# A change to a kernel

A Trainium2 kernel in raw Bass. Each change is traced through the code before it is run; then its result is given, and at the end why.

## The inputs

From the reference program:

~~~python
kernel_name = 'mk_lm_tower_d1_tok_ids1024_r4_c0cdb6'
~~~

The reference program's inputs, by name, type and shape:

~~~text
x: int32 [4, 1024]
L0_tok_coeff_weight: float32 [50257, 4]
L0_tok_base_embed_weight: float32 [4, 256]
L0_tok_lang_bias: float32 [4, 256]
L0_attn_Wv: float32 [256, 256]
L0_attn_bv: float32 [256]
L0_attn_Wo: float32 [256, 256]
L0_attn_bo: float32 [256]
L0_ffn_moe_router: float32 [256, 8]
L0_ffn_moe_w13: float32 [8, 256, 1024]
L0_ffn_moe_w2: float32 [8, 512, 256]
~~~

## The kernel

This version passes the check below. Parts that the changes do not touch are left out, as marked.

~~~python
from contextlib import ExitStack
import concourse.bass as bass
from concourse import mybir
F32 = mybir.dt.float32
BF16 = mybir.dt.bfloat16
F16 = mybir.dt.float16
I32 = mybir.dt.int32
U32 = mybir.dt.uint32
ALU = mybir.AluOpType
ACT = mybir.ActivationFunctionType
X = mybir.AxisListType.X
ds = bass.ds
P = 128
NBATCH, S, D = 4, 1024, 256
T = NBATCH * S
NT = T // P
KT = S // P
H = 16
# ... lines 19 to 21 left out
E, FF = 8, 512
# ... lines 23 to 30 left out
ETILES = 2 * T // P + E
ECOLS = ETILES + 2
USUAL = ETILES - 4
SAFE = 40.0
PAIRS_EARLY = 5
XW = D + 2
FREE = 2
# ... lines 38 to 58 left out
def weights_phase(nc, g, ins, sem, tmp):
    PS = g.PS
    base_s, lb_s, cst_s = tmp("base_s", [NB, D]), tmp("lb_s", [NB, D]), tmp("cst_s", [NB, D])
    bt, bc, msum = tmp("bt", [NB, D]), tmp("bc", [NB, D]), tmp("msum", [NB, 2])
    wvT_s = tmp("wvT_s", [P, 2, D])
# ... lines 64 to 70 left out
    mod_i, mod_sel = tmp("mod_i", [P, P], I32), tmp("mod_sel", [P, P])
# ... lines 72 to 74 left out
    dve_step, pe_step = sem("w_dve_step"), sem("w_pe_step")
# ... lines 76 to 78 left out
    dve_out = sem("w_dve_out")
    with nc.Block() as block:
        @block.sync
        def _(sp):
# ... lines 83 to 92 left out
            sp.wait_ge(dve_out, BC)
# ... lines 94 to 96 left out
        def _(pool):
            step = Chain(pool, pool_step)
            pool.wait_ge(x_in, 16)
            for t in range(NT):
                pool.indirect_dma_start(g.cw[:, t, :], None, ins["coeff"],
                                        bass.IndirectOffsetOnAxis(g.xi[:, t:t + 1].bitcast(U32), 0)).then_inc(gathered, 16)
                if t == 0:
                    step(pool.memset(g.ident[:], 0.0))
                    step(pool.affine_select(g.ident[:], g.ident[:], [[-1, P]], ALU.not_equal, 1.0, 0, 1))
                    step(pool.tensor_copy(g.identb[:], g.ident[:]))
                    step(pool.tensor_copy(g.identh[:], g.ident[:]))
                    step(pool.memset(head_mask[:], 1.0))
                    step(pool.affine_select(head_mask[:], head_mask[:], [[P, 2], [-DK, H]], ALU.is_ge, 0.0, 0, 1))
                    step(pool.affine_select(head_mask[:], head_mask[:], [[-P, 2], [DK, H]], ALU.is_ge, 0.0, DK - 1, -1))
                    step(pool.iota(mod_i[:], [[1, P]], P, -1))
                    step(pool.memset(g.resid[:], 0.0))
                    step(pool.memset(g.kr[:], 0.0))
                    ones_at = g.kr[0:H].rearrange("p (h r) -> p h r", h=H)[:, :, 0:NSPLIT * NA]
                    ones_at = ones_at.rearrange("p h (s n) -> p h s n", n=NA)[:, :, :, NB]
                    step(pool.affine_select(ones_at, ones_at, [[-1, H], [0, NSPLIT]], ALU.not_equal, 1.0, 0, 1))
                    pool.iota(g.iota_p[:], [[0, 1]], 0, 1).then_inc(const_ready, 1)
            pool.wait_ge(gathered, 16 * NT)
        @block.vector
        def _(dve):
            link = Chain(dve, dve_step)
            def give(instruction):
                instruction.then_inc(dve_out, 1)
# ... lines 124 to 126 left out
            link(dve.tensor_tensor(base_s[:], base_s[:], lb_s[:], ALU.add))
            link(dve.tensor_scalar(cst_s[:], cst_s[:], 0.1, None, ALU.mult))
            link(dve.scalar_tensor_tensor(bt[:], base_s[:], float(D) ** 0.5, cst_s[:], ALU.mult, ALU.add))
            link(dve.reduce_sum(msum[:, 0:1], bt[:], X))
            link(dve.tensor_scalar(msum[:, 1:2], msum[:, 0:1], -1.0 / D, None, ALU.mult))
            give(dve.tensor_scalar(bc[:], bt[:], msum[:, 1:2], None, ALU.add))
            dve.wait_ge(pe_step, 1)
            give(dve.tensor_copy(bcT[:], PS[:, 0, 0:2 * NB].rearrange("p (c n) -> p c n", c=2)))
            dve.wait_ge(dve_out, BCT)
            link(dve.tensor_copy(bcT_wide[:], bcT[:].unsqueeze(3).to_broadcast([P, 2, NB, P])))
            dve.wait_ge(pe_step, 2)
            dve.tensor_copy(m5T[:, :, NB:NA], bv_s[:].unsqueeze(2))
            give(dve.tensor_copy(m5T[:, :, 0:NB], PS[:, 1, 0:2 * NB].rearrange("p (c n) -> p c n", c=2)))
            dve.wait_ge(dve_out, M5T)
# ... lines 141 to 150 left out
            give(last)
# ... lines 152 to 155 left out
            give(dve.tensor_scalar(mod_sel[:], mod_i[:], 0.0, None, ALU.is_equal))
            link(dve.tensor_scalar(g.iota_p[:], g.iota_p[:], PART - 1, None, ALU.bitwise_and))
            link(dve.tensor_copy(g.part_r[:], g.iota_p[:]))
            for col, first in ((0, 3 * NA), (1, 5 * NA)):
                dve.tensor_scalar(g.part_c[:, col:col + 1], g.part_r[:], float(first), -1.0, ALU.is_ge, ALU.mult)
            dve.wait_ge(pe_step, 3)
            dve.tensor_scalar(g.vb[:], PS[:, 3, 0:NB * NB], 1.0 / D, None, ALU.mult)
            dve.wait_ge(pe_step, 4)
# ... lines 164 to 166 left out
            link(dve.scalar_tensor_tensor(kres[:], k1[:], g.part_c[0:PART, 0:1], k_rows, ALU.mult, ALU.add))
            link(dve.tensor_copy(k2[:], kres[:]))
            link(dve.scalar_tensor_tensor(g.krb[0:PART, :], k2[:], g.part_c[0:PART, 1:2], kres[:], ALU.mult, ALU.add))
            dve.wait_ge(pe_step, 5)
# ... lines 171 to 178 left out
            give(dve.tensor_copy(bias_wide[:], m_rep[:, :, NB:NA].to_broadcast([P, H, NR])))
        @block.tensor
        def _(pe):
            pe.wait_ge(const_ready, 1)
            pe.wait_ge(dve_out, BC)
            for c in range(2):
                last = pe.transpose(PS[:, 0, NB * c:NB * c + NB], bc[:, P * c:P * c + P], g.ident[0:NB, 0:NB])
            last.then_inc(pe_step, 1)
            pe.wait_ge(dve_out, BCT)
# ... lines 188 to 192 left out
            last.then_inc(pe_step, 1)
# ... lines 194 to 198 left out
            last.then_inc(pe_step, 1)
            pe.wait_ge(dve_out, KMOV)
# ... lines 201 to 206 left out
            last.then_inc(pe_step, 1)
            pe.wait_ge(dve_out, MMASK)
# ... lines 209 to 211 left out
            last.then_inc(pe_step, 1)
            pe.wait_ge(dve_out, MREP)
# ... lines 214 to 218 left out
def pair_products(pe, g, ks, bank, paired):
    for i, k in enumerate(ks):
        for c in range(2):
            pe.matmul(g.PS[:, bank + i, 0:D], g.m_blk[:, c, 2 * k:2 * k + 2].rearrange("p h j n -> p (h j n)"),
                      g.woT_s[:, c, :], start=c == 0, stop=c == 1)
        for c in range(2):
            last = pe.matmul(g.PS[:, bank + i, D:2 * D], g.bias_wide[:, 2 * k:2 * k + 2].rearrange("p h r -> p (h r)"),
                             g.woT_s[:, c, :], start=c == 0, stop=c == 1)
        last.then_inc(paired, 1)
def copy_pairs(act, g, ks, bank, paired, copied):
    for i, k in enumerate(ks):
        act.wait_ge(paired, i + 1)
        act.copy(g.pair[:, k, :], g.PS[:, bank + i, :]).then_inc(copied, 1)
def tokens_phase(nc, g, sem, tmp):
    PS = g.PS
# ... lines 234 to 241 left out
    dve_step, dve_out, act_step, pe_step = sem("t_dve_step"), sem("t_dve_out"), sem("t_act_step"), sem("t_pe_step")
# ... lines 243 to 246 left out
    UT = NT // 8
# ... lines 248 to 250 left out
    with nc.Block() as block:
# ... lines 252 to 259 left out
        def _(dve):
            link = Chain(dve, dve_step)
            def give(instruction):
                instruction.then_inc(dve_out, 1)
            link(dve.tensor_reduce(tmax[:], g.cw[:], X, ALU.max))
            give(dve.tensor_tensor(g.cw[:], g.cw[:], tmax[:].unsqueeze(2).to_broadcast([P, NT, NB]), ALU.subtract))
            def own_times_a(n):
                dve.wait_ge(u_mm, n + 1)
                tiles = slice(UT * n, UT * n + UT)
                dve.tensor_tensor(u_a[:, tiles], PS[:, 4 + n % 4, 0:UT * H * NA].rearrange("p (t h n) -> p t h n", t=UT, n=NA),
                                  g.xtok[:, tiles, XR0:XC0].unsqueeze(2).to_broadcast([P, UT, H, NA]), ALU.mult).then_inc(u_times_a, 1)
            dve.wait_ge(act_step, 1)
            link(dve.reduce_sum(csum[:], g.cw[:], X))
# ... lines 273 to 279 left out
            link(dve.reduce_sum(var[:], qv, X))
            give(dve.tensor_scalar(var[:], var[:], 0.0, EPS, ALU.max, ALU.add))
# ... lines 282 to 285 left out
            give(dve.memset(g.xtok[:, :, XR0 + NB:XC0], 1.0))
            dve.wait_ge(dve_out, XTOK)
            xa = g.xtok[:, :, XR0:XC0]
            link(dve.tensor_copy(a_part[:, 0], xa))
            link(dve.tensor_tensor(a_res[:, 0], xa, a_part[:, 0], ALU.subtract))
            link(dve.tensor_copy(a_part[:, 1], a_res[:, 0]))
            link(dve.tensor_tensor(a_res[:, 1], a_res[:, 0], a_part[:, 1], ALU.subtract))
# ... lines 293 to 297 left out
            give(dve.tensor_copy(ak_rep[:], ak_one[:].unsqueeze(2).to_broadcast([P, NT, 4, PART])))
# ... lines 299 to 310 left out
            link(dve.reduce_sum(diag[:].rearrange("p t h -> p (t h)"), u_a.rearrange("p t h n -> p (t h) n"), X))
            give(dve.tensor_reduce(dmax[:], diag[:].rearrange("p t h -> p h t"), X, ALU.max))
            dve.wait_ge(pe_step, 1)
            link(dve.tensor_reduce(gmax[:, 0:1], PS[0:H, 0, 0:P], X, ALU.max))
            give(dve.tensor_scalar(gmax[:, 1:2], gmax[:, 0:1], -1.0, None, ALU.mult))
            dve.wait_ge(dve_out, GMAX)
            link(dve.tensor_copy(shift_p[:, 0:1], gmax[:, 1:2]))
            link(dve.tensor_tensor(shift_r[:, 0:1], gmax[:, 1:2], shift_p[:, 0:1], ALU.subtract))
            link(dve.tensor_copy(shift_p[:, 1:2], shift_r[:, 0:1]))
            link(dve.tensor_tensor(shift_r[:, 1:2], shift_r[:, 0:1], shift_p[:, 1:2], ALU.subtract))
# ... lines 321 to 323 left out
            dve.wait_ge(pe_step, 2)
            link(dve.tensor_reduce(gall[:, 0:1], PS[0:1, 1, 0:H], X, ALU.max))
            link(dve.tensor_scalar(gall[:, 1:2], gall[:, 0:1], SAFE, None, ALU.is_le))
            link(dve.tensor_scalar(gall[:, 0:1], gall[:, 1:2], -1.0, 1.0, ALU.mult, ALU.add))
            give(dve.tensor_copy(g.flag[:], gall[:, 0:1]))
        @block.scalar
        def _(act):
            act.wait_ge(dve_out, SUBMAX)
            act.activation(g.cw[:], g.cw[:], ACT.Exp).then_inc(act_step, 1)
            act.activation(gall[0:1, 0:1], g.ident[0:1, 0:1], ACT.Sqrt)
            act.wait_ge(dve_out, VAR)
            act.activation(rstd[:], var[:], ACT.Sqrt).then_inc(act_step, 1)
            copy_pairs(act, g, range(PAIRS_EARLY, KT), 4, paired, pairs_copied)
            for n in range(1, 8, 2):
                act.wait_ge(xT_mm, n + 1)
                act.copy(g.xT[:, 512 * n:512 * n + 512], PS[0:XROWS, n, :]).then_inc(xT_copied[1], 1)
            for n in range(1, 4, 2):
                act.wait_ge(ak_mm, n + 1)
                act.copy(g.ak[:, S * n:S * n + S], PS[:, n, :].bitcast(BF16)).then_inc(ak_copied[1], 1)
        @block.gpsimd
        def _(pool):
            step = Chain(pool, pool_step)
            pool.memset(g.xq[:], 1.0).then_inc(xq_ready, 1)
            pool.memset(g.va[:], 0.0).then_inc(va_zeroed, 1)
            step(pool.memset(g.fold_sel[:], 0.0))
            picks = g.fold_sel[:].rearrange("p (c s r) -> p c s r", c=2, s=4)
# ... lines 350 to 356 stand in the diff
            step(pool.tensor_copy(g.iota_h[:], g.iota_i[:]))
            pairs = g.iota_i[:, 0:2 * KT].rearrange("p (k t) -> p k t", k=2)
            step(pool.iota(pairs, [[1, 2], [2 * P, KT]], 1, 2))
            step(pool.tensor_copy(g.pair_no[:], pairs))
        @block.tensor
        def _(pe):
            def own_scores(n):
# ... lines 364 to 373 left out
            pe.wait_ge(dve_out, XTOK)
            for t in range(NT):
                if t == 16:
                    pe.wait_ge(pairs_copied, KT - PAIRS_EARLY)
                last = pe.transpose(PS[0:XROWS, t // 4, P * (t % 4):P * (t % 4) + P], g.xtok[:, t, :], g.ident[:])
                if t % 4 == 3:
                    last.then_inc(xT_mm, 1)
            pe.wait_ge(dve_out, AKREP)
            for b in range(NBATCH):
                pe.wait_ge(xT_copied[b % 2], b // 2 + 1)
                for t in range(KT):
                    last = pe.transpose(PS[:, b, :].bitcast(BF16)[:, P * t:P * t + P],
                                        ak_rep[:, KT * b + t].rearrange("p k r -> p (k r)"), g.identb[:])
# ... lines 387 to 389 left out
            pe.wait_ge(dve_out, DMAX)
            pe.wait_ge(ak_copied[0], 2)
            pe.wait_ge(ak_copied[1], 2)
            pe.transpose(PS[0:H, 0, 0:P], dmax[:], g.ident[:]).then_inc(pe_step, 1)
            pe.wait_ge(dve_out, GMAX)
            pe.transpose(PS[0:1, 1, 0:H], gmax[:, 0:1], g.ident[0:H, 0:H]).then_inc(pe_step, 1)
def row_maxima_phase(nc, g, sem, tmp):
    PS = g.PS
    xTr, xtile = tmp("xTr", [P, T]), tmp("xtile", [XROWS, 2, P])
# ... lines 399 to 402 left out
    turned, taken = sem("rm_turned"), sem("rm_taken")
    with nc.Block() as block:
        @block.sync
        def _(sp):
            needed = sp.value_load(g.flag[0:1, 0:1], min_val=0, max_val=1)
            with sp.If(needed > 0):
                sp.wait_ge(zeroed, 2)
                for k in range(4):
                    sp.dma_start(xTr[32 * k:32 * k + NA, :], g.xT[XR0:XC0, 0:T]).then_inc(replicated, 16)
                sp.wait_ge(replicated, 64)
        @block.vector
        def _(dve):
            needed = dve.value_load(g.flag[0:1, 0:1], min_val=0, max_val=1)
            with dve.If(needed > 0):
                dve.sem_inc(u_copied, FREE)
                dve.sem_inc(maxed, FREE)
# ... lines 419 to 421 left out
                with dve.Fori(0, NBATCH) as b:
                    with dve.Fori(0, KT) as q:
                        t = b * KT + q
                        dve.wait_ge(u_mm, t + FREE)
                        dve.tensor_copy(xtile[:, 0, :], g.xT[:, ds(t * P, P)]).then_inc(tile_in, 1)
                        dve.wait_ge(u_mm, t + 1 + FREE)
                        dve.wait_ge(scored, t * H + FREE)
                        for k in range(4):
                            r = slice(32 * k, 32 * k + 32)
                            last = dve.tensor_copy(u_s[r, :, k, :], PS[r, 0, :].rearrange("p (h q) -> p h q", h=HG))
                        last.then_inc(u_copied, 1)
                        for h in range(H):
                            dve.wait_ge(scored, t * H + h + 1 + FREE)
                            m = 2 + 2 * (h % 2)
                            dve.tensor_reduce(rmax[:, ds(t, 1), h], PS[:, m:m + 2, :].rearrange("p b k -> p (b k)").unsqueeze(1), X, ALU.max).then_inc(maxed, 1)
                dve.wait_ge(maxed, NT * H + FREE)
# ... lines 438 to 441 left out
                for n in range(8):
                    dve.wait_ge(turned, n + 1)
                    at, shift = slice(512 * n, 512 * n + 512), PS[0:H, n, :]
                    link(dve.tensor_copy(part[:, 0], shift))
                    link(dve.tensor_tensor(rest[:, 0], shift, part[:, 0], ALU.subtract))
                    link(dve.tensor_copy(part[:, 1], rest[:, 0]))
                    link(dve.tensor_tensor(rest[:, 1], rest[:, 0], part[:, 1], ALU.subtract))
# ... lines 449 to 452 left out
        def _(pe):
            needed = pe.value_load(g.flag[0:1, 0:1], min_val=0, max_val=1)
            with pe.If(needed > 0):
                pe.sem_inc(u_mm, FREE)
                pe.sem_inc(scored, FREE)
                pe.wait_ge(replicated, 64)
                with pe.Fori(0, NBATCH) as b:
                    with pe.Fori(0, KT) as q:
                        t = b * KT + q
                        pe.wait_ge(tile_in, t + 1)
                        pe.wait_ge(u_copied, t + FREE)
# ... lines 464 to 467 left out
                        pe.wait_ge(u_copied, t + 1 + FREE)
                        for h in range(H):
                            m = 2 + 2 * (h % 2)
                            pe.wait_ge(maxed, t * H + max(h - 1, 0) + FREE)
                            for c in range(2):
                                last = pe.matmul(PS[:, m + c, :], u_s[:, h // 4, h % 4, :],
                                                 xTr[:, ds(b * S + c * 512, 512)], start=True, stop=True)
                            last.then_inc(scored, 1)
                pe.wait_ge(negated, 1)
                for n in range(8):
                    for i in range(4):
                        last = pe.transpose(PS[0:H, n, P * i:P * i + P], g.xtok[:, 4 * n + i, 0:H], g.ident[:])
                    last.then_inc(turned, 1)
def attention_phase(nc, g, sem, tmp):
    PS = g.PS
# ... lines 483 to 496 left out
    with nc.Block() as block:
        @block.tensor
        def _(pe):
# ... lines 500 to 508 left out
            def scores(u):
                if u >= BUFS:
                    pe.wait_ge(exp_done, u - BUFS + 1)
                for i, item in enumerate(unit_items(u)):
# ... lines 513 to 515 left out
                    r, k0 = slice(32 * slot, 32 * slot + 32), S * (grp // HG) + P * kt
# ... lines 517 to 572 left out
        def _(dve):
            def query_features(grp, half):
# ... lines 575 to 578 left out
                dve.scalar_tensor_tensor(ures[:], u1[:], g.part_c[:, 0:1], PS[:, UB, :], ALU.mult, ALU.add).then_inc(u_read, 1)
# ... lines 580 to 584 left out
                dve.scalar_tensor_tensor(qf[:, grp % 2, 512 * half:512 * half + 512], u2[:], g.part_c[:, 1:2], ures[:],
                                         ALU.mult, ALU.add).then_inc(qf_ready, 1)
# ... lines 587 to 611 left out
def residual_phase(nc, g, out, sem, tmp):
    PS = g.PS
    stats, mean_d = tmp("stats", [P, NT, 6]), tmp("mean_d", [P, NT])
    zT_mm, zT_copied = sem("zT_mm"), [sem("zT_copied_act"), sem("zT_copied_dve")]
    def copy_blocks(copy, eng, i):
        for b in range(NBATCH):
            eng.wait_ge(zT_mm, b + 1)
            for jp in range(2):
                r = NR * i + 32 * jp
                src = PS[32 * i:32 * i + 32, 2 * (b % 2):2 * (b % 2) + 2, :].rearrange("p c (k q r) -> p (c k) q r", k=4, q=2)
                last = copy(g.z_blk[r:r + 32, KT * b:KT * b + KT, NR * i:NR * i + NR], src[:, :, jp, :])
# ... lines 623 to 625 left out
    out_rows = out[0:T].rearrange("(t p) d -> p t d", p=P)
    with nc.Block() as block:
# ... lines 628 to 634 left out
        def _(pe):
            for t in range(NT):
# ... lines 637 to 640 left out
                last = pe.transpose(PS[0:NR, 2 * (b % 2) + k // 4, P * (k % 4):P * (k % 4) + P],
                                    g.z[:, b, 2 * k:2 * k + 2].rearrange("p h j n -> p (h j n)"), g.ident[:])
                if k == KT - 1:
                    last.then_inc(zT_mm, 1)
            for t in range(NT):
# ... lines 646 to 650 left out
                pe.matmul(PS[:, bank, 0:D], g.xT[:, P * t:P * t + P], g.resid[:], start=True, stop=False)
                pe.matmul(PS[:, bank, 0:D], g.z_blk[:, t, :], g.pair[:, k, 0:D], start=False, stop=True).then_inc(h_mm, 1)
        @block.scalar
        def _(act):
            copy_blocks(act.copy, act, 0)
        @block.vector
        def _(dve):
            link = Chain(dve, dve_step)
            copy_blocks(dve.tensor_copy, dve, 1)
            for t in range(NT):
                dve.wait_ge(h_mm, t + 1)
                dve.tensor_tensor(g.h1[:, t, :], PS[:, 4 + t % 4, 0:D], g.pair[:, t % KT, D:2 * D], ALU.add).then_inc(h_copied, 1)
# ... lines 663 to 668 left out
            dve.tensor_tensor(g.mean[:], stats[:, :, 1], stats[:, :, 4], ALU.add)
            dve.tensor_tensor(g.var[:], stats[:, :, 2], stats[:, :, 5], ALU.add)
            link(dve.tensor_tensor(mean_d[:], stats[:, :, 1], stats[:, :, 4], ALU.subtract))
            dve.tensor_scalar(g.mean[:], g.mean[:], -0.5, None, ALU.mult)
            dve.tensor_scalar(g.var[:], g.var[:], 1.0 / D, None, ALU.mult)
            link(dve.tensor_tensor(mean_d[:], mean_d[:], mean_d[:], ALU.mult))
            link(dve.tensor_scalar(mean_d[:], mean_d[:], 0.25, EPS, ALU.mult, ALU.add))
            dve.tensor_tensor(g.var[:], g.var[:], mean_d[:], ALU.add)
def routing_phase(nc, g, router, w13, w2, sem, tmp):
    PS = g.PS
    XB, WB = 4, 4
    xn, x_parts, xnT = tmp("xn", [P, XB, D]), tmp("x_parts", [P, 2, XB, 2, D], F16), tmp("xnT", [P, 2, 2, P])
    w_raw = tmp("w_raw", [P, WB, 2 * FF])
# ... lines 682 to 686 left out
    tiles_i, tiles = tmp("tiles_i", [P, E], I32), tmp("tiles", [P, E])
    first, shift = [tmp(f"first{i}", [P, E]) for i in range(4)], tmp("shift", [P, E])
    pos, pos_i, pos_r, pos_j = (tmp("pos", [P, 2, NT]), tmp("pos_i", [P, 2, 2, NT], I32), tmp("pos_r", [P, 2, NT]),
                                tmp("pos_j", [P, 2, NT]))
    HB = 8
    hot_r, hot_j = tmp("hot_r", [P, HB, P], F16), tmp("hot_j", [P, HB, ECOLS], F16)
    idx = tmp("idx", [P, 2, ECOLS], I32)
    idx_f, filled, te_f = tmp("idx_f", [P, 2, ECOLS]), tmp("filled", [P, NBATCH, ECOLS]), tmp("te_f", [P, 2, ECOLS])
    xn_ready, hi_ready, lo_ready = sem("xn_ready"), sem("hi_ready"), sem("lo_ready")
    xn_turned, xnT_copied, l_mm, rt_in = sem("xn_turned"), sem("xnT_copied"), sem("l_mm"), sem("rt_in")
    w_in, w_hi, w_lo = [sem(f"w_in{k}") for k in range(WB)], sem("w_hi"), sem("w_lo")
    x_stored = [sem("x_stored0"), sem("x_stored1")]
# ... lines 699 to 705 stand in the diff
            pieces.append((w13[e, P * c:P * c + P, :], g.w13_p[:, 0, c, e, :], g.w13_p[:, 1, c, e, :], None))
        pieces.append((w2[e].rearrange("(c p) d -> p c d", p=P), g.w2_p[:, 0, :, e, :], g.w2_p[:, 1, :, e, :], 4))
    def raw(n):
        piece = w_raw[:, n % WB, :]
        return piece.rearrange("p (c d) -> p c d", c=4) if pieces[n][3] else piece
    with nc.Block() as block:
        @block.sync
        def _(sp):
            sp.dma_start(rt_s[:], router.rearrange("(c p) e -> p c e", p=P)).then_inc(rt_in, 16)
            loaded = 0
            for q in range(NT // XB + 1):
# ... lines 717 to 722 left out
                if q < NT // XB:
                    sp.wait_ge(hi_ready, XB * q + XB)
                    sp.wait_ge(lo_ready, XB * q + XB)
                    sp.dma_start(g.xrows.rearrange("(t p) d -> p t d", p=P)[:, XB * q:XB * q + XB, 0:D],
                                 x_parts[:, q % 2].rearrange("p t c d -> p t (c d)").bitcast(I32)).then_inc(x_stored[q % 2], 16)
            sp.wait_ge(dve_out, WEIGHTS)
            sp.dma_start(g.xrows.rearrange("(t p) d -> p t d", p=P)[:, :, D:XW],
                         g.wgt[:].bitcast(I32)).then_inc(wgt_stored, 16)
# ... lines 731 to 734 left out
        def _(pool):
            for n in range(len(pieces)):
                pool.wait_ge(w_hi, n + 1)
                pool.tensor_tensor(pieces[n][2], raw(n), pieces[n][1], ALU.subtract).then_inc(w_lo, 1)
        @block.scalar
        def _(act):
            def weights(n):
                act.wait_ge(w_in[n % WB], 16 * (n // WB + 1))
                act.copy(pieces[n][1], raw(n)).then_inc(w_hi, 1)
            def turned_copy(t):
# ... lines 745 to 747 left out
                act.copy(xnT[:, t % 2].rearrange("p c q -> p (c q)"), PS[:, t % 2, 0:2 * P]).then_inc(xnT_copied, 1)
            act.activation(rstd[:], g.var[:], ACT.Sqrt).then_inc(act_step, 1)
            for t in range(NT):
# ... lines 751 to 754 left out
                act.copy(x_parts[:, q % 2, t % XB, 0, :], xn[:, t % XB, :]).then_inc(hi_ready, 1)
# ... lines 756 to 760 left out
            act.wait_ge(dve_out, TOPDIFF)
# ... lines 762 to 765 left out
        def _(pe):
# ... lines 767 to 772 left out
            for t in range(NT):
                pe.wait_ge(xn_ready, t + 1)
                if t >= 2:
                    pe.wait_ge(xnT_copied, t - 1)
                for c in range(2):
                    last = pe.transpose(PS[:, t % 2, P * c:P * c + P], xn[:, t % XB, P * c:P * c + P], g.ident[:])
                last.then_inc(xn_turned, 1)
                if t >= 1:
                    logit(t - 1)
            logit(NT - 1)
# ... lines 783 to 788 stand in the diff
                pe.matmul(PS[:, 2, ECOLS * b:ECOLS * b + ECOLS], hot_r[:, n % HB, :], hot_j[:, n % HB, :],
                          start=n % (2 * KT) == 0, stop=n % (2 * KT) == 2 * KT - 1).then_inc(hot_used, 1)
        @block.vector
        def _(dve):
            link = Chain(dve, dve_step)
            def give(instruction):
                instruction.then_inc(dve_out, 1)
            def low_part(t):
                dve.wait_ge(hi_ready, t + 1)
                parts = x_parts[:, t // XB % 2, t % XB]
                dve.tensor_tensor(parts[:, 1, :], xn[:, t % XB, :], parts[:, 0, :], ALU.subtract).then_inc(lo_ready, 1)
# ... lines 800 to 803 left out
            for t in range(NT):
# ... lines 805 to 807 left out
                dve.tensor_scalar(xn[:, t % XB, :], g.h1[:, t, :], rstd[:, t:t + 1], g.mean[:, t:t + 1],
                                  ALU.mult, ALU.add).then_inc(xn_ready, 1)
# ... lines 810 to 818 left out
            give(dve.tensor_tensor(g.wgt[:, :, 0], top[:, :, 1], top[:, :, 0], ALU.subtract))
# ... lines 820 to 827 left out
            link(dve.tensor_tensor(chosen[:], picked[:, 0].rearrange("p t e -> p e t"),
                                   picked[:, 1].rearrange("p t e -> p e t"), ALU.add))
            src, step = chosen, 1
            while step < NT:
                dst = count[(step.bit_length() - 1) % 2]
                dve.tensor_copy(dst[:, :, 0:step], src[:, :, 0:step])
                link(dve.tensor_tensor(dst[:, :, step:], src[:, :, step:], src[:, :, 0:NT - step], ALU.add))
                src, step = dst, 2 * step
            give(dve.tensor_copy(tiles[:], src[:, :, NT - 1]))
            dve.tensor_tensor(place[:], src[:], chosen[:], ALU.subtract)
            dve.wait_ge(act_step, 2)
            link(dve.tensor_scalar(g.wgt[:, :, 0], g.wgt[:, :, 1], 1.0, None, ALU.add))
            link(dve.reciprocal(g.wgt[:, :, 0], g.wgt[:, :, 0]))
            link(dve.tensor_tensor(g.wgt[:, :, 1], g.wgt[:, :, 1], g.wgt[:, :, 0], ALU.mult))
            give(dve.tensor_tensor(g.wgt[:, :, 1], g.wgt[:, :, 1], g.wgt[:, :, 0], ALU.subtract))
            dve.wait_ge(pe_step, 1)
            link(dve.tensor_scalar(shift[:], PS[:, 1, 0:E], float(P - 1), None, ALU.add))
            link(dve.tensor_copy(tiles_i[:], shift[:]))
            link(dve.tensor_scalar(tiles_i[:], tiles_i[:], 7, None, ALU.logical_shift_right))
            link(dve.tensor_copy(tiles[:], tiles_i[:]))
            src = tiles
            for i, step in enumerate((1, 2, 4)):
                dve.tensor_copy(first[i][:, 0:step], src[:, 0:step])
                link(dve.tensor_tensor(first[i][:, step:], src[:, step:], src[:, 0:E - step], ALU.add))
                src = first[i]
            link(dve.tensor_tensor(first[3][:], src[:], tiles[:], ALU.subtract))
            link(dve.scalar_tensor_tensor(shift[:], first[3][:], float(P), PS[:, 0, 0:E], ALU.mult, ALU.add))
            link(dve.tensor_tensor(place[:], place[:], shift[:].unsqueeze(2).to_broadcast([P, E, NT]), ALU.add))
            for k in range(2):
                last = dve.tensor_tensor(prod[:, k], picked[:, k], place[:].rearrange("p e t -> p t e"), ALU.mult)
            link(last)
            link(dve.reduce_sum(pos[:], prod[:], X))
            link(dve.tensor_copy(pos_i[:, 0], pos[:]))
# ... lines 861 to 866 stand in the diff
                    dve.wait_ge(hot_used, n - HB + 1)
                dve.tensor_scalar(hot_r[:, n % HB, :], g.iota_h[:], pos_r[:, k, t:t + 1], None, ALU.is_equal)
                dve.tensor_scalar(hot_j[:, n % HB, :], g.iota_h[:, 0:ECOLS], pos_j[:, k, t:t + 1], g.pair_no[:, k, t % KT:t % KT + 1],
                                  ALU.is_equal, ALU.mult).then_inc(hot_ready, 1)
            link(dve.memset(te_f[:, 0, :], 0.0))
            for e in range(1, E):
# ... lines 873 to 878 stand in the diff
            dve.wait_ge(hot_used, 2 * NT)
            slot = PS[:, 2, 0:NBATCH * ECOLS].rearrange("p (b j) -> p b j", b=NBATCH)
            for b in range(NBATCH):
                last = dve.tensor_scalar(filled[:, b, :], slot[:, b, :], 0.0, float(2 * S * b - 4 * T - 1), ALU.is_gt, ALU.mult)
            link(last)
            link(dve.tensor_tensor(filled[:], filled[:], slot, ALU.add))
            link(dve.reduce_sum(idx_f[:, 0, :], filled[:].rearrange("p b j -> p j b"), X))
            link(dve.tensor_scalar(idx_f[:, 0, :], idx_f[:, 0, :], float(4 * T), None, ALU.add))
            link(dve.tensor_copy(idx[:, 0], idx_f[:, 0, :]))
            dve.tensor_scalar(idx[:, 1], idx[:, 0], 1, None, ALU.bitwise_and)
# ... lines 889 to 903 stand in the diff
    hidT_ready, y_mm, y_copied, y_free = sem("hidT_ready"), sem("y_mm"), sem("y_copied"), sem("y_free")
    hid_step, weighed = sem("hid_step"), sem("weighed")
    XB, HTB, YB = 0, 5, (6, 7)
    def up_bank(k):
        return 1 + 2 * k
    def steps(eng, body, end):
        more = eng.value_load(g.more[0:1, 0:1], min_val=0, max_val=1)
        with eng.Fori(0, USUAL // 2) as i:
            body(i)
        with eng.If(more > 0):
            with eng.Fori(USUAL // 2, ETILES // 2) as i:
                body(i)
            end(ETILES)
        with eng.If(more < 1):
            end(USUAL)
    with nc.Block() as block:
        @block.sync
        def _(sp):
            sp.sem_inc(y_free, FREE + 1)
            def relay(i):
                for k in range(2):
                    sp.wait_ge(y_out[k], i * 16 + 16)
                    sp.sem_inc(y_free, 1)
            def end(tiles):
                pass
            steps(sp, relay, end)
        @block.gpsimd
        def _(pool):
            def gather(j):
# ... lines 933 to 976 stand in the diff
                pe.wait_ge(xs_in[k], arrived)
                if copied is not None:
                    pe.wait_ge(x_copied, copied)
                for c in range(4):
                    last = pe.transpose(PS[:, XB, :].bitcast(F16)[:, P * c:P * c + P], xs[:, k, P * c:P * c + P], g.identh[:])
                last.then_inc(x_turned, 1)
            def up(k, e, copied, free):
                pe.wait_ge(x_copied, copied)
                pe.wait_ge(hid_ready, free)
                for half in range(2):
                    terms = [(c, a, w) for c in range(2) for a, w in ((0, 0), (0, 1), (1, 0))]
                    for n, (c, a, w) in enumerate(terms):
                        last = pe.matmul(PS[:, up_bank(k) + half, :], xsT[:, k, 2 * a + c, :],
                                         g.w13_p[:, w, c, ds(e, 1), FF * half:FF * half + FF].rearrange("p e f -> p (e f)"),
                                         start=n == 0, stop=n == len(terms) - 1)
                last.then_inc(up_mm, 1)
# ... lines 993 to 1003 stand in the diff
                pe.wait_ge(y_copied, free)
                terms = [(c, a, w) for c in range(4) for a, w in ((0, 0), (0, 1), (1, 0))]
                for n, (c, a, w) in enumerate(terms):
                    last = pe.matmul(PS[:, YB[k], 0:D], hidT[:, k, 4 * a + c, :],
                                     g.w2_p[:, w, c, ds(e, 1), :].rearrange("p e d -> p (e d)"),
                                     start=n == 0, stop=n == len(terms) - 1)
                last.then_inc(y_mm, 1)
            def expert(col):
                return pe.value_load(g.tile_expert[0:1, ds(col, 1) if not isinstance(col, int) else slice(col, col + 1)],
                                     min_val=0, max_val=E - 1)
            pe.sem_inc(hid_turned, FREE)
            pe.sem_inc(y_mm, FREE)
# ... lines 1016 to 1018 left out
            up(0, expert(1), 1, FREE)
            def body(i):
                for k in range(2):
                    j = i * 2 + k
                    up(1 - k, expert(j + 2), j + 2, j + FREE)
                    turn_x(k, i * 16 + 32, j + 2)
                    turn_hidden(k, j + 1 + FREE, j + FREE)
                    down(1 - k, expert(j), j + FREE, j - 1 + FREE)
            def end(tiles):
                down(1, expert(tiles), tiles + FREE, tiles - 1 + FREE)
            steps(pe, body, end)
        @block.scalar
        def _(act):
            def copy_x(k, turned, used):
                act.wait_ge(x_turned, turned)
                if used is not None:
                    act.wait_ge(up_mm, used)
                act.copy(xsT[:, k].rearrange("p c q -> p (c q)"), PS[:, XB, :].bitcast(F16)[:, 0:4 * P]).then_inc(x_copied, 1)
            def silu(k, up_done, free):
# ... lines 1038 to 1049 stand in the diff
            silu(0, 1, FREE)
            def body(i):
                for k in range(2):
# ... lines 1053 to 1084 stand in the diff
            steps(dve, body, end)
def tower(nc, ins, out):
    with ExitStack() as whole:
        def held(name, shape, dt=F32):
            return whole.enter_context(nc.sbuf_tensor(name, shape, dt))
        def sem(name):
            return whole.enter_context(nc.semaphore(name))
        g = Parts()
        g.PS = whole.enter_context(nc.psum_tensor("PS", [P, 8, 512], F32))
        g.xrows = nc.dram_tensor("xrows", (T, XW), I32, kind="Internal").ap()
        g.ident = held("ident", [P, P])
        g.identb = held("identb", [P, P], BF16)
        g.identh = held("identh", [P, P], F16)
        g.fold_sel = held("fold_sel", [P, 64])
        g.tri = held("tri", [P, P])
        g.ones = held("ones", [P, P])
        g.iota_i = held("iota_i", [P, P], I32)
        g.iota_r, g.iota_h = held("iota_r", [P, P]), held("iota_h", [P, P], F16)
        g.pair_no = held("pair_no", [P, 2, KT])
        g.iota_p = held("iota_p", [P, 1], I32)
        g.part_r = held("part_r", [P, 1])
# ... lines 1106 to 1112 stand in the diff
        g.x_in, g.gathered, g.h1_stored, g.h1_stores = sem("x_in"), sem("gathered"), sem("h1_stored"), NT // 4
        def phase(run, *args):
            with ExitStack() as own:
                run(*args, sem, lambda name, shape, dt=F32: own.enter_context(nc.sbuf_tensor(name, shape, dt)))
        g.h1 = held("h1", [P, NT, D])
        with ExitStack() as to_residual:
            def kept(name, shape, dt=F32):
                return to_residual.enter_context(nc.sbuf_tensor(name, shape, dt))
            g.pair, g.resid = kept("pair", [P, KT, 2 * D]), kept("resid", [XROWS, D])
            g.z, g.xT = kept("z", [P, NBATCH, H, NJ // 2, NB]), kept("xT", [XROWS, T])
            g.z_blk = kept("z_blk", [P, NT, P])
            with ExitStack() as attending:
                def here(name, shape, dt=F32):
                    return attending.enter_context(nc.sbuf_tensor(name, shape, dt))
                g.xi = here("xi", [P, NT], I32)
# ... lines 1128 to 1130 left out
                g.krb, g.xq = here("krb", [P, H * PART], BF16), here("xq", [P, T], BF16)
                g.xtok = here("xtok", [P, NT, XROWS])
                g.ak = here("ak", [P, T], BF16)
                g.va = here("va", [P, NT, 2, PART])
                with ExitStack() as setting_up:
                    def early(name, shape):
                        return setting_up.enter_context(nc.sbuf_tensor(name, shape, F32))
                    g.woT_s, g.m_blk = early("woT_s", [P, 2, D]), early("m_blk", [P, 2, H, NJ, NB])
# ... lines 1139 to 1144 left out
        g.w13_p, g.w2_p = held("w13_p", [P, 2, 2, E, 2 * FF], BF16), held("w2_p", [P, 2, 4, E, D], BF16)
        phase(routing_phase, nc, g, ins["router"], ins["w13"], ins["w2"])
        phase(experts_phase, nc, g, out)
def kernel(**inputs):
# ... lines 1149 to 1151 left out
    from concourse.bass_utils import run_bass_kernel_spmd as run
    given = {k: np.asarray(v) for k, v in inputs.items()}
    bv, bo = given["L0_attn_bv"], given["L0_attn_bo"]
    arrays = {
        "x_t": np.ascontiguousarray(given["x"].reshape(NT, P).T),
# ... lines 1157 to 1159 left out
        "wvT": np.ascontiguousarray(given["L0_attn_Wv"].T),
        "bv_col": np.ascontiguousarray(bv.reshape(2, P).T),
        "woT": np.ascontiguousarray(given["L0_attn_Wo"].T),
        "bo": np.ascontiguousarray(bo.reshape(1, D)),
        "router": np.ascontiguousarray(given["L0_ffn_moe_router"]),
        "w13": np.ascontiguousarray(given["L0_ffn_moe_w13"]),
        "w2": np.ascontiguousarray(given["L0_ffn_moe_w2"]),
    }
# ... lines 1168 to 1174 stand in the diff
~~~

## The check

Each version is built for the chip and then run in the instruction-level simulator with its race detector on. The run must end, and the outputs must be finite and agree with the reference within bounds. A version can fail by a data race, a semaphore race, a deadlock, NaN or inf, wrong values, a read of memory that it has not written, or a refusal by the build. The simulator fills memory that was never written with NaN and refuses most reads of bytes that still belong to an earlier tile.

## Change 1, to the kernel above

~~~diff
--- before.py
+++ after.py
@@ -350,7 +350,7 @@
             step(pool.affine_select(picks, picks, [[-8, 2], [-32, 4], [-1, 8]], ALU.not_equal, 1.0, 0, 1))
             step(pool.memset(g.ones[:], 1.0))
             step(pool.affine_select(g.tri[:], g.ones[:], [[1, P]], ALU.is_gt, 0.0, 0, -1))
-            step(pool.iota(g.spare_i[:], [[0, 1]], T, 1))
+            step(pool.iota(g.spare_i[:], [[0, ECOLS // 2], [P, 2]], T, 1))
             step(pool.tensor_copy(g.spare_row[:], g.spare_i[:]))
             step(pool.iota(g.iota_i[:], [[1, P]], 0, 0))
             step(pool.tensor_copy(g.iota_r[:], g.iota_i[:]))
@@ -699,7 +699,8 @@
     dve_step, dve_out, act_step, pe_step = sem("r_dve_step"), sem("r_dve_out"), sem("r_act_step"), sem("r_pe_step")
     hot_ready, hot_used = sem("hot_ready"), sem("hot_used")
     wgt_stored = sem("wgt_stored")
-    TOPDIFF, ROWTOT, WEIGHTS = range(1, 4)
+    near, near_p = tmp("near", [P, NT]), tmp("near_p", [P, 1])
+    TOPDIFF, ROWTOT, WEIGHTS, NEAR = range(1, 5)
     pieces = []
     for e in range(E):
         for c in range(2):
@@ -783,6 +784,8 @@
             pe.wait_ge(dve_out, ROWTOT)
             pe.matmul(PS[:, 0, 0:E], g.tri[:], tiles[:], start=True, stop=True)
             pe.matmul(PS[:, 1, 0:E], g.ones[:], tiles[:], start=True, stop=True).then_inc(pe_step, 1)
+            pe.wait_ge(dve_out, NEAR)
+            pe.matmul(PS[0:1, 4, 0:1], near_p[:], g.ones[:, 0:1], start=True, stop=True).then_inc(pe_step, 1)
             for n in range(2 * NT):
                 pe.wait_ge(hot_ready, n + 1)
                 b = n // (2 * KT)
@@ -861,6 +864,10 @@
             link(dve.tensor_scalar(pos_i[:, 1], pos_i[:, 0], 7, None, ALU.logical_shift_right))
             link(dve.tensor_copy(pos_j[:], pos_i[:, 1]))
             link(dve.scalar_tensor_tensor(pos_r[:], pos_j[:], -float(P), pos[:], ALU.mult, ALU.add))
+            link(dve.tensor_tensor(near[:], pos_j[:, 0], pos_j[:, 1], ALU.subtract))
+            link(dve.tensor_tensor(near[:], near[:], near[:], ALU.mult))
+            link(dve.tensor_scalar(near[:], near[:], 1.0, None, ALU.is_le))
+            give(dve.reduce_sum(near_p[:], near[:], X))
             for n in range(2 * NT):
                 t, k = n // 2, n % 2
                 if n >= HB:
@@ -873,6 +880,9 @@
                 link(dve.scalar_tensor_tensor(te_f[:, e % 2, :], g.iota_r[:, 0:ECOLS], first[3][:, e:e + 1],
                                               te_f[:, (e + 1) % 2, :], ALU.is_ge, ALU.add))
             link(dve.tensor_scalar(shift[0:1, 0:1], first[2][0:1, E - 1:E], float(USUAL), None, ALU.is_gt))
+            dve.wait_ge(pe_step, 2)
+            link(dve.tensor_tensor(shift[0:1, 0:1], shift[0:1, 0:1], PS[0:1, 4, 0:1], ALU.add))
+            link(dve.tensor_scalar(shift[0:1, 0:1], shift[0:1, 0:1], 1.0, None, ALU.min))
             dve.tensor_copy(g.more[:], shift[0:1, 0:1])
             link(dve.tensor_copy(g.tile_expert[:, 1:ECOLS + 1], te_f[0:1, (E - 1) % 2, :]))
             dve.tensor_copy(g.tile_expert[:, 0:1], g.tile_expert[:, 1:2])
@@ -889,15 +899,15 @@
             link(dve.tensor_scalar(idx[:, 0], idx[:, 0], 1, None, ALU.logical_shift_right))
             dve.tensor_copy(g.second[:], idx[:, 1])
             link(dve.tensor_copy(idx_f[:, 0, :], idx[:, 0]))
-            link(dve.tensor_scalar(idx_f[:, 0, :], idx_f[:, 0, :], g.spare_row[:], None, ALU.min))
+            link(dve.tensor_tensor(idx_f[:, 0, :], idx_f[:, 0, :], g.spare_row[:], ALU.min))
             link(dve.tensor_copy(g.idx_tok[:], idx_f[:, 0, :]))
 def experts_phase(nc, g, out, sem, tmp):
     PS = g.PS
     xs_w, xsT = tmp("xs", [P, 2, XW], I32), tmp("xsT", [P, 2, 4, P], F16)
     xs = xs_w[:].bitcast(F16)
-    act_s, hid = tmp("act_s", [P, 2, FF]), tmp("hid", [P, FF])
-    hid_p, hidT = tmp("hid_p", [P, 2, 2, FF], BF16), tmp("hidT", [P, 2, 8, P], BF16)
-    y_s, weight = tmp("y_s", [P, 2, D]), tmp("weight", [P, ECOLS + 1])
+    act_s, hid = tmp("act_s", [P, 2, FF]), tmp("hid", [P, 2, FF])
+    hidT = tmp("hidT", [P, 2, 8, P], BF16)
+    y_s, weight = tmp("y_s", [P, 2, D]), tmp("weight", [P, 2])
     xs_in, y_out = [sem("xs_in0"), sem("xs_in1")], [sem("y_out0"), sem("y_out1")]
     zeroed, x_turned, x_copied, up_mm = sem("zeroed"), sem("x_turned"), sem("x_copied"), sem("up_mm")
     silu_done, hid_ready, hid_turned = sem("silu_done"), sem("hid_ready"), sem("hid_turned")
@@ -933,44 +943,33 @@
                 pool.indirect_dma_start(xs_w[:, j % 2, :], None, g.xrows,
                                         bass.IndirectOffsetOnAxis(g.idx_tok[:, j:j + 1].bitcast(U32), 0),
                                         bounds_check=T - 1, oob_is_err=False).then_inc(xs_in[j % 2], 16)
-            def weigh(j):
-                pool.wait_ge(xs_in[j % 2], 16 * (j // 2 + 1))
-                pair = xs_w[:, j % 2, D:XW].bitcast(F32)
-                pool.tensor_scalar(weight[:, j + 1:j + 2], g.second[:, j:j + 1], pair[:, 1:2], pair[:, 0:1],
-                                   ALU.mult, ALU.add).then_inc(weighed, 1)
-            pool.memset(weight[:, 0:1], 0.0).then_inc(weighed, 1)
             pool.wait_ge(zeroed, 1)
             gather(0)
             gather(1)
-            def scatter(m):
+            def scatter(m, apart):
                 pool.wait_ge(y_copied, m + 2 + FREE)
-                if m >= 1:
-                    pool.wait_ge(y_out[(m - 1) % 2], 16 * ((m - 1) // 2 + 1))
-                else:
+                if m >= apart:
+                    pool.wait_ge(y_out[(m - apart) % 2], 16 * ((m - apart) // 2 + 1))
+                if m == 0:
                     pool.wait_ge(g.h1_stored, 16 * g.h1_stores)
                 pool.indirect_dma_start(out, bass.IndirectOffsetOnAxis(g.idx_tok[:, m:m + 1].bitcast(U32), 0),
-                                        y_s[:, m % 2, :], None, bounds_check=T + P - 1, oob_is_err=True,
+                                        y_s[:, m % 2, :], None, bounds_check=T + 2 * P - 1, oob_is_err=True,
                                         compute_op=ALU.add).then_inc(y_out[m % 2], 16)
-            def ahead(first, last):
-                for j in range(first, last):
-                    weigh(j - 2)
-                    pool.wait_ge(weighed, j)
-                    pool.wait_ge(x_turned, j - 1)
+            def run(tiles, apart):
+                for j in range(2, tiles + 2):
+                    pool.wait_ge(weighed, j - 1)
                     gather(j)
                     if j >= 5:
-                        scatter(j - 5)
-            def end(tiles):
+                        scatter(j - 5, apart)
                 for m in range(tiles - 3, tiles):
-                    scatter(m)
+                    scatter(m, apart)
                 for k in range(2):
                     pool.wait_ge(y_out[k], 16 * (tiles // 2))
             more = pool.value_load(g.more[0:1, 0:1], min_val=0, max_val=1)
-            ahead(2, USUAL + 2)
             with pool.If(more > 0):
-                ahead(USUAL + 2, ETILES + 2)
-                end(ETILES)
+                run(ETILES, 1)
             with pool.If(more < 1):
-                end(USUAL)
+                run(USUAL, 2)
         @block.tensor
         def _(pe):
             def turn_x(k, arrived, copied):
@@ -993,11 +992,8 @@
             def turn_hidden(k, ready, free):
                 pe.wait_ge(hid_ready, ready)
                 pe.wait_ge(hidT_ready, free)
-                for a in range(2):
-                    for c in range(4):
-                        n = 4 * a + c
-                        last = pe.transpose(PS[:, HTB, :].bitcast(BF16)[:, P * n:P * n + P],
-                                            hid_p[:, k, a, P * c:P * c + P], g.identb[:])
+                for c in range(4):
+                    last = pe.transpose(PS[:, HTB, P * c:P * c + P], hid[:, k, P * c:P * c + P], g.ident[:])
                 last.then_inc(hid_turned, 1)
             def down(k, e, ready, free):
                 pe.wait_ge(hidT_ready, ready)
@@ -1038,12 +1034,10 @@
                 act.wait_ge(up_mm, up_done)
                 act.wait_ge(hid_ready, free)
                 act.activation(act_s[:, k, :], PS[:, up_bank(k), :], ACT.Silu).then_inc(silu_done, 1)
-            def copy_y(k, m, ready, free, known):
+            def copy_y(k, ready, free):
                 act.wait_ge(y_mm, ready)
                 act.wait_ge(y_free, free)
-                act.wait_ge(weighed, known)
-                act.activation(y_s[:, k, :], PS[:, YB[k], 0:D], ACT.Copy,
-                               scale=weight[:, ds(m, 1) if not isinstance(m, int) else slice(m, m + 1)]).then_inc(y_copied, 1)
+                act.copy(y_s[:, k, :], PS[:, YB[k], 0:D]).then_inc(y_copied, 1)
             act.sem_inc(y_copied, FREE)
             copy_x(0, 1, None)
             copy_x(1, 2, None)
@@ -1053,32 +1047,42 @@
                     j = i * 2 + k
                     silu(1 - k, j + 2, j + FREE)
                     copy_x(k, j + 3, j + 1)
-                    copy_y(1 - k, j, j + 1 + FREE, j - 2 + FREE + 1, j + 1)
+                    copy_y(1 - k, j + 1 + FREE, j - 2 + FREE + 1)
             def end(tiles):
-                copy_y(1, tiles, tiles + 1 + FREE, tiles - 2 + FREE + 1, tiles + 1)
+                copy_y(1, tiles + 1 + FREE, tiles - 2 + FREE + 1)
             steps(act, body, end)
         @block.vector
         def _(dve):
             def hidden(k, n, free):
                 dve.wait_ge(silu_done, n + 1)
                 dve.wait_ge(hid_turned, free)
-                dve.tensor_tensor(hid[:], act_s[:, k, :], PS[:, up_bank(k) + 1, :], ALU.mult).then_inc(hid_step, 1)
-                dve.wait_ge(hid_step, n * 2 + 1)
-                dve.tensor_copy(hid_p[:, k, 0, :], hid[:]).then_inc(hid_step, 1)
-                dve.wait_ge(hid_step, n * 2 + 2)
-                dve.tensor_tensor(hid_p[:, k, 1, :], hid[:], hid_p[:, k, 0, :], ALU.subtract).then_inc(hid_ready, 1)
-                dve.wait_ge(hid_ready, n + 1 + FREE)
+                dve.wait_ge(weighed, n + 1)
+                dve.scalar_tensor_tensor(hid[:, k, :], act_s[:, k, :], weight[:, k:k + 1], PS[:, up_bank(k) + 1, :],
+                                         ALU.mult, ALU.mult).then_inc(hid_ready, 1)
+            def weigh(k, j, turned, used):
+                dve.wait_ge(x_turned, turned)
+                if used is not None:
+                    dve.wait_ge(hid_ready, used)
+                pair = xs_w[:, k, D:XW].bitcast(F32)
+                dve.tensor_scalar(weight[:, k:k + 1], g.second[:, ds(j, 1) if not isinstance(j, int) else slice(j, j + 1)],
+                                  pair[:, 1:2], pair[:, 0:1], ALU.mult, ALU.add).then_inc(weighed, 1)
             dve.memset(xs_w[:].bitcast(F32), 0.0).then_inc(zeroed, 1)
             dve.memset(hidT[:], 0.0).then_inc(zeroed, 1)
             dve.sem_inc(hid_ready, FREE)
             dve.sem_inc(hidT_ready, FREE)
+            weigh(0, 0, 1, None)
+            weigh(1, 1, 2, None)
             hidden(0, 0, FREE)
             def body(i):
                 for k in range(2):
                     j = i * 2 + k
+                    weigh(k, j + 2, j + 3, j + 1 + FREE)
                     dve.wait_ge(hid_turned, j + 1 + FREE)
                     dve.wait_ge(y_mm, j + FREE)
-                    dve.tensor_copy(hidT[:, k].rearrange("p c q -> p (c q)"), PS[:, HTB, :].bitcast(BF16)).then_inc(hidT_ready, 1)
+                    dve.tensor_copy(hidT[:, k, 0:4].rearrange("p c q -> p (c q)"), PS[:, HTB, :]).then_inc(hid_step, 1)
+                    dve.wait_ge(hid_step, j + 1)
+                    dve.tensor_tensor(hidT[:, k, 4:8].rearrange("p c q -> p (c q)"), PS[:, HTB, :],
+                                      hidT[:, k, 0:4].rearrange("p c q -> p (c q)"), ALU.subtract).then_inc(hidT_ready, 1)
                     hidden(1 - k, j + 1, j + FREE)
             def end(tiles):
                 pass
@@ -1106,7 +1110,7 @@
         g.part_c = held("part_c", [P, 2])
         g.flag, g.more = held("flag", [1, 1], I32), held("more", [1, 1], I32)
         g.idx_tok, g.second = held("idx_tok", [P, ECOLS], I32), held("second", [P, ECOLS])
-        g.spare_i, g.spare_row = held("spare_i", [P, 1], I32), held("spare_row", [P, 1])
+        g.spare_i, g.spare_row = held("spare_i", [P, ECOLS], I32), held("spare_row", [P, ECOLS])
         g.tile_expert = held("tile_expert", [1, ECOLS + 1], I32)
         g.wgt, g.mean, g.var = held("wgt", [P, NT, 2]), held("mean", [P, NT]), held("var2", [P, NT])
         g.iota_e = g.iota_r[:, 0:E]
@@ -1168,7 +1172,7 @@
     nc = bacc.Bacc("TRN2", target_bir_lowering=False, num_devices=1)
     ins = {name: nc.dram_tensor(name, a.shape, mb.dt.from_np(a.dtype), kind="ExternalInput").ap()
            for name, a in arrays.items()}
-    out = nc.dram_tensor("out", (T + P, D), F32, kind="ExternalOutput").ap()
+    out = nc.dram_tensor("out", (T + 2 * P, D), F32, kind="ExternalOutput").ap()
     tower(nc, ins, out)
     r = run(nc, [arrays], core_ids=[0])
     return r.results[0]["out"][:T].reshape(NBATCH, S, D)
~~~

### Trace

1. Hunks in order.
   - `spare_i` iota gets pattern `[[0, ECOLS // 2], [P, 2]]`.
   - Routing gains `near`, `near_p` and a fourth `dve_out` value, NEAR.
   - PE gains one matmul into `PS[0:1, 4, 0:1]`.
   - DVE gains four near instructions, then two instructions on `shift` after `pe_step` 2.
   - The min against `spare_row` becomes `tensor_tensor`.
   - `hid` is two fp32 slots, `hid_p` goes, and `weight` is `[P, 2]`.
   - Pool loses `weigh` and the `x_turned` wait. `scatter` gets `apart`, and the loop moves into `run`.
   - `turn_hidden` makes four fp32 transposes into bank 5.
   - `copy_y` loses its scale and its `weighed` wait.
   - DVE gains `weigh`, a one-instruction `hidden`, and a split of `hidT` read from PSUM.
   - The spare tiles grow to `[P, ECOLS]`, and `out` grows by P rows.

2. Constants: T=4096, NT=32, ETILES=72, ECOLS=74, USUAL=68, FREE=2. The iota gives 37*2=74 values, 4096+p+128*(j%2), into a `[P, 74]` tile. Does the builder want the output view to have the pattern's dimensions? The printed code uses a 3-D view for `pairs`, but the Trainium skill does not say. The element counts agree; this stays a small risk. `spare_row` is copied at the same shape, and all of `idx_f[:, 0, :]`, `[P, 74]`, meets a `[P, 74]` operand. Both are SBUF fp32 operands.

3. Spare indices. An empty slot gives 4T, shifted right to 8192, and the min takes 4096+p+128*(j%2), at most 4351. The scatter bound is T+2P-1=4351 and `out` has 4352 rows. The gather bound T-1 still skips these rows.

4. NEAR. The DVE gives are TOPDIFF, ROWTOT, WEIGHTS, then the `reduce_sum` to `near_p`, so NEAR=4 arrives before the hot loop. PE waits for 4 before its first hot matmul, and DVE needs `hot_used` only from n=8, after NEAR. There is no cycle. `near` is written whole by the first subtract, and each step is linked. `near_p` `[128,1]` times `g.ones[:, 0:1]` gives `[1,1]` in bank 4. The bank of the logits is in left-out lines, but `pos_j` descends from the chosen experts, so any logit reads precede NEAR.

5. `pe_step` reaches 1 with the ones matmul and 2 with the near matmul. DVE waits for 2, then reads bank 4 while PE may be writing bank 2. The Trainium skill's page on PSUM says that different banks do not collide. `tensor_tensor` has one PSUM input. `shift[0:1, 0:1]` is 0 or 1, the count is added, the min with 1 follows, and both are linked before `g.more` is copied. `more` stays within `max_val=1`.

6. Weighing on DVE. Who fills `weight`? `weigh(0,0,1,None)` waits `x_turned` 1. PE increments that after waiting on `xs_in[0]`, so the rows have landed. `weigh(1,1,2,None)` is alike. In the body at j=0: `weigh(0, 2, 3, 3)` needs `x_turned` 3 and `hid_ready` 3; `hidden(0,0)` brought `hid_ready` from 2 to 3. At j=10: tile 12, `x_turned` 13, `hid_ready` 13, which hidden tile 10 reached in body 9. At j=71: tile 73, the last column of `second`, whose size is 74. In the usual path, j=67 reads column 69. `hidden` waits `weighed` n+1, so the same-engine scalar read has a semaphore, as the Trainium skill's page on VectorE demands.

7. Slot reuse of `xs_w`. `gather(j)` waits `weighed` j-1, meaning tiles up to j-2 are weighed. Gather 2 waits 1 and gather 12 waits 11. Weighing followed `x_turned`, so both the PE transposes and the DVE read precede the overwrite. The removed `x_turned` wait is thus implied. The removed Pool memset also removes the extra count on `weighed`; DVE is now its only incrementer.

8. Is there a cycle through weighing? DVE body j first waits for PE to turn tile j+2. PE needs `hid_ready` j+2 (hidden j-1), `x_copied` j+2 (ACT body j-1), and gather j+2. Pool needs `weighed` j+1, already reached in body j-2, and before that gather issues scatter j-4. That scatter waits `y_copied` j, made in ACT body j-3. All of these come from earlier bodies. First trip: gather 2 needs only `weighed` 1, from the prologue. Last trip: gather reaches tiles+1, and PE turns and DVE weighs tiles+1. The chain closes.

9. `hid`. In body j, hidden tile j+1 writes slot (j+1)%2 after `hid_turned` j+2, which covers tile j-1, the previous user. DVE already waited j+3 in this body. `hid_ready` now follows the single instruction reading `act_s` and the upper bank, so silu and `up` may reuse both. The operands are one PSUM tensor, one SBUF tensor and an SBUF scalar, which are legal.

10. Transposes: four of 128 fp32 columns are 512*4=2048 bytes, exactly bank 5. `g.ident` is fp32 like `hid`. The next write waits `hidT_ready` j+2, which DVE increments only after its second PSUM read, so PE and DVE do not meet in the bank.

11. `hidT`. The first copy casts to bf16 in chunks 0:4 and increments `hid_step` to j+1. The wait is j+1: 1 at j=0, 11 at j=10, 72 at j=71. The subtract then fills 4:8. `down` uses index `4 * a + c`, matching. Slot k was last read by `down` of tile j-2, covered by `y_mm` j+2. The zeroing of `hidT` covers the dummy read before tile 0.

12. Output copy. ACT body j copies tile j-1 with `y_mm` j+3 and `y_free` j+1. At j=3 (tile 2) it needs 4, from the initial 3 plus the relay of tile 0. The dummy tile goes to slot 1 and is rewritten by tile 1 before scatter 1, which waits `y_copied` 5. Weighting each hidden row before the linear product equals scaling afterwards.

13. Scatter with `apart` 2. Scatters 0 and 1 have no wait between them; scatter 2 waits `y_out[0]` 16, scatter 11 waits `y_out[1]` 80, scatter 67 waits `y_out[1]` 528. Each semaphore has one DMA in flight. Scatter 0 still waits `h1_stored`, and later scatters follow it on Pool. Could m and m-1 touch one row? The Trainium skill's page on DMA warns that an accumulate reads and later writes with nothing held between. A token in adjacent or equal tiles makes `(pos_j0-pos_j1)^2 <= 1`, so `more` becomes 1 and `apart` 1 is used. Spare rows differ by parity. Within one tile the tokens are distinct, as experts fill separate tiles. Real overlap is therefore excluded; a detector that counts the whole of `out` for an indirect DMA would object, which the printed lines cannot settle.

14. The spare rows are accumulated into. Their initialization is not printed for the old 128 rows either; if left-out lines wrote `out[T:T+P]`, the new 128 would be bare. `out_rows` covers only `out[0:T]`, and `h1_stores` is NT//4, which hints at no such write. This remains a risk.

15. End: `run(tiles)` scatters up to tiles-4 in the loop, then three more; the final waits are 16*34 or 16*36. `steps` uses the same `more`. Space: the spare tiles add 584 bytes throughout, routing adds 132, and experts shrink; no total can be formed.

16. Weighing up: no printed line gives a certain fault. The riskiest new access is the pair of overlapping accumulating scatters, closed by the `near` term in `g.more` and the parity spare rows. Lesser doubts are the iota view and the initial spare rows. The forecast is a pass.

Verdict before the run: it passes the check (chance of passing: 79 in 100).

### Result

The version passed the check. It also gave the right result on a Trainium2 chip.

## Why change 1 passed

A near version failed with a data race:

~~~text
RaceCondition: Single-core race (core 0)
WRITE(weight) without proper synchronization with prior op READ(weight) which is DVE instruction #715, but this WRITE is only synchronized with DVE instructions through #713.
Prior Instruction I-9538 : DVE TensorScalarPtr wait:S[weighed]>=1 out=[dt.float32@hid_set:[[1024, 128], [1, 512]]] in=[dt.float32@act_s_set:[[1024, 128], [1, 512]], dt.float32@weight_set:[[2, 128], [1, 1]], dt.float32@PS_set+1024:[[4096, 128], [1, 512]]] op0=AluOpType.mult reverse0=False op1=AluOpType.mult reverse1=False apply_transpose=False is_tensor_scalar_addr=False is_scalar_tensor_tensor=True is_tensor_tensor_scan=False negate_second_output=False  update:S[hid_ready]++1
[cut]
~~~

From that version to this one (the hunks that bear on the fault; 5 others are left out):

~~~diff
--- before.py
+++ after.py
@@ -1060,6 +1060,8 @@
                 dve.scalar_tensor_tensor(hid[:, k, :], act_s[:, k, :], weight[:, k:k + 1], PS[:, up_bank(k) + 1, :],
                                          ALU.mult, ALU.mult).then_inc(hid_ready, 1)
-            def weigh(k, j, turned):
+            def weigh(k, j, turned, used):
                 dve.wait_ge(x_turned, turned)
+                if used is not None:
+                    dve.wait_ge(hid_ready, used)
                 pair = xs_w[:, k, D:XW].bitcast(F32)
                 dve.tensor_scalar(weight[:, k:k + 1], g.second[:, ds(j, 1) if not isinstance(j, int) else slice(j, j + 1)],
@@ -1069,11 +1071,11 @@
             dve.sem_inc(hid_ready, FREE)
             dve.sem_inc(hidT_ready, FREE)
-            weigh(0, 0, 1)
-            weigh(1, 1, 2)
+            weigh(0, 0, 1, None)
+            weigh(1, 1, 2, None)
             hidden(0, 0, FREE)
             def body(i):
                 for k in range(2):
                     j = i * 2 + k
-                    weigh(k, j + 2, j + 3)
+                    weigh(k, j + 2, j + 3, j + 1 + FREE)
                     dve.wait_ge(hid_turned, j + 1 + FREE)
                     dve.wait_ge(y_mm, j + FREE)
~~~

The easiest place to break is the reuse of the two-column `weight`. In the passing kernel each tile had its own column of `[P, ECOLS + 1]`, so nothing was overwritten. Now body j calls `weigh(k, j + 2, j + 3, j + 1 + FREE)`, which writes column k, last read by `hidden` of tile j.

That read ends with `.then_inc(hid_ready, 1)`. DVE first adds FREE = 2, so tile j brings `hid_ready` to j + 3, exactly the value `dve.wait_ge(hid_ready, used)` awaits. For j = 0 it is 3, from `hidden(0, 0, FREE)`.

The near version waited only on `x_turned`. Its message names a WRITE of `weight` against I-9538, the `scalar_tensor_tensor` that waits `weighed` >= 1, which is tile 0. The writer is likely `weigh(0, 2, 3)` in body 0. The write was synchronized with DVE only through #713, not the reader #715. `x_turned` comes from PE transposes and says nothing of that DVE read.

The rule comes from the message: DVE program order alone does not order a write after an earlier DVE read. The VectorE page measures a missing wait only for a read after a write; what this order does on the chip was not run.

The spare-row hunks separate neighbouring empty slots by parity under `apart` 2; the near version's run shows nothing about them.

The trace in hindsight. Step 6 decided it in numbers: `hid_ready` 3 for j = 0 and 13 for j = 10, the count tile j's `hidden` reaches. It never said that this guards the overwrite of a `weight` column, and step 16 ranked the scatters as riskiest instead, so the real hazard was closed without being named.



Step 2's doubt about the iota view, step 13's about the detector on overlapping scatters and step 14's about the added spare rows are settled for this check; the chip's right result is one more observation. Step 14 rested on left-out lines, as did part of step 4 (the bank of the logits) and step 11's dummy read of `hidT`, whose wait is not printed.

To carry over. When a per-tile scalar buffer shrinks to a two-slot ring written and read on DVE, check that each rewrite has a wait or an explicit drain that covers the instruction that last read that slot, not only a wait on the semaphore announcing new input.
